# A change to a kernel

A Trainium2 kernel in raw Bass. Each change is traced through the code before it is run; then its result is given, and at the end why.

## The inputs

From the reference program:

~~~python
kernel_name = 'mk_gps_d1_gnn_r8_8b9cd9'
~~~

The reference program's inputs, by name, type and shape:

~~~text
x: float32 [6250, 512]
src: int32 [100000]
dst: int32 [100000]
L0_gnn_W_self: float32 [512, 512]
L0_gnn_W_neigh: float32 [512, 512]
L0_gnn_bias: float32 [512]
L0_gnn_gamma: float32 [512]
L0_gnn_beta: float32 [512]
L0_mix_w_qkv: float32 [1536, 512]
L0_mix_w_out: float32 [512, 512]
L0_mix_b_out: float32 [512]
L0_ffn_gate_w: float32 [8, 512]
L0_ffn_gate_b: float32 [8]
L0_ffn_sw1: float32 [2, 256, 512]
L0_ffn_sb1: float32 [2, 256]
L0_ffn_sw2: float32 [2, 512, 256]
L0_ffn_sb2: float32 [2, 512]
L0_ffn_rw1: float32 [8, 256, 512]
L0_ffn_rb1: float32 [8, 256]
L0_ffn_rw2: float32 [8, 512, 256]
L0_ffn_rb2: float32 [8, 512]
~~~

## The kernel

This version passes the check below. Parts that the changes do not touch are left out, as marked.

~~~python
from contextlib import ExitStack
import concourse.bass as bass
from concourse import mybir
ALU = mybir.AluOpType
ACT = mybir.ActivationFunctionType
AX_X = mybir.AxisListType.X
F32 = mybir.dt.float32
F16 = mybir.dt.float16
I32 = mybir.dt.int32
U32 = mybir.dt.uint32
N, D = 6250, 512
E_EDGES = 100000
T = 125
NT = N // T
G = 2
NG = NT // G
GT = G * T
KC = D // 128
SLOTS = 17
SPAN = SLOTS * 128
EPAD = E_EDGES + SPAN
EP, EC = 125, E_EDGES // 125
NE, FE = 8, 256
NS = 2
# ... lines 25 to 30 stand in the diff
SPLIT = 9
NEWTON = 3
# ... lines 33 to 36 left out
KVQ, SN, GW, W1, W2, HB, MH, KBOUND = range(8)
FFB = 4 * KC * FE
HELD = 4
OVER = NS + NE - HELD
def gps_layer_kernel(nc, x, edges, dst_flat, w_kv, w_q, w_sn, w_out, w_gate, w_1, w_2, b_1, b_2, rows, gate_b, out):
    table = nc.dram_tensor("table", [N, 2 * D], F16).ap()
    xnt = nc.dram_tensor("xnt", [NG, 128, 2 * KC * GT], F16).ap()
    x2d = nc.dram_tensor("x2d", [NG, 128, G * D], F32).ap()
# ... lines 45 to 51 stand in the diff
            return ctx.enter_context(nc.sbuf_tensor(name, shape, dt))
        names = """
            dst_in kv_in q_in sn_in wg_in ff_in0 ff_in1 small_in wout_in
            consts iota_set ident_set
            mx_done mx_turned mx_spread mx_scale w_conv_hi w_conv_lo ff_out ff_back
# ... lines 57 to 61 left out
            xt_in xg_in q_ps q_neg q_exp q_relu q_phi q_u den_ps q_den q_rec q_hat q_hi q_lo
            e_in0 e_in1 gathered_a0 gathered_a1 gathered_b0 gathered_b1 onehot0 onehot1
# ... lines 64 to 70 stand in the diff
        sem = {n: ctx.enter_context(nc.semaphore(n)) for n in names}
        def pair(name):
# ... lines 73 to 75 left out
        blocks = sb("Wff", [128, NS + NE + 1, FFB], F16)
        Wff = blocks[:, 1:NS + NE + 1]
# ... lines 78 to 84 stand in the diff
        beta_bc = sb("beta_bc", [128, D], F32)
        gateb_bc = sb("gateb_bc", [128, NE], F32)
        ident = sb("ident", [128, 128], F32)
        blk = sb("blk", [128, 128], F32)
        ones = sb("ones", [128, 1], F32)
        ones16 = sb("ones16", [128, 1], F16)
        half = sb("half", [128, 1], F32)
        tiny = sb("tiny", [128, 1], F32)
        zeros16 = sb("zeros16", [1, D], F16)
# ... lines 94 to 97 left out
        ohs = sb("ohs", [128, SLOTS * T + SLOTS * T % 2], F16)
        ohc = [sb(f"ohc{j}", [128, T], F16) for j in range(G)]
        no_nodes = ohs[:, 0:2 * NE * CAP // 128].bitcast(I32)
        after = ohs[0:T, 0:2 * 3 * 2 * NT].bitcast(F32).rearrange("p (r n) -> p r n", r=3)
        row2 = ohs[0:T, 2 * 6 * NT:2 * 6 * NT + 2 * 64].bitcast(F32).rearrange("p (r n) -> p r n", r=4)
        mx = sb("mx", [128, 24], F32)
        mg = sb("mg", [128, 8], F32)
# ... lines 105 to 118 left out
        dg = sb("dg", [T, 2, 2], F32)
# ... lines 120 to 128 left out
        chosen = sb("chosen", [T, 2, NE], F16)
        before = sb("before", [T, NE], F16)
        place = sb("place", [T, 2, NE], F32)
# ... lines 132 to 138 stand in the diff
        pos = pos_all[0:T]
        yi = [sb(f"yi{b}", [128, 4], I32) for b in range(2)]
# ... lines 141 to 144 left out
        idx = sb("idx", [128, 4], I32)
        sched2 = sb("sched2", [T, 16], I32)
        RING = SLOTS * 2 * D // 2
        region1 = sb("region1", [128, RING], F32)
        ring = [over[:, 0:2 * RING].rearrange("p (s n) -> p s n", s=SLOTS),
                region1[:, :].bitcast(F16).rearrange("p (s n) -> p s n", s=SLOTS)]
# ... lines 151 to 157 stand in the diff
            v = region[0:parts, at[0]:at[0] + words]
            at[0] += words
            assert at[0] <= region.shape[1]
            return v if dt == F32 else v.bitcast(dt)
# ... lines 162 to 174 left out
        ysb = carve(region1, 2 * D).rearrange("p (c n) -> p c n", c=2)
# ... lines 176 to 179 left out
        region2 = sb("region2", [128, 11168], F32)
# ... lines 181 to 191 left out
        d_i = first_i.bitcast(I32)
        junk = carve(region2, EC)
        n_i = junk.bitcast(I32)
        diag = carve(region2, 8, parts=8)
        largest = carve(region2, 1, parts=8)
        thr_col = carve(region2, 1)
# ... lines 198 to 203 stand in the diff
        xTg = carve(region2, 2 * KC * GT, F16).rearrange("p (s k n) -> p s k n", s=2, k=KC)
        qe = carve(region2, KC * GT).rearrange("p (k n) -> p k n", k=KC)
        hh = carve(region2, G * D)
        qr = hh[:, 0:KC * GT].rearrange("p (k n) -> p k n", k=KC)
        hh = hh[0:T, :].rearrange("p (j n) -> p j n", j=G)
        qh = carve(region2, 2 * KC * GT, F16).rearrange("p (s k n) -> p s k n", s=2, k=KC)
# ... lines 210 to 223 left out
        bank = [ctx.enter_context(nc.psum_tensor(f"bank{b}", [128, 512], F32)) for b in range(8)]
# ... lines 225 to 245 left out
        raw_sn = region2[:, 4096:8192]
        halves_sn = [slice(h * KC * D, (h + 1) * KC * D) for h in range(2)]
        wlist = [(raw_k, Wk.rearrange("p s k n -> p s (k n)"), KVQ),
# ... lines 249 to 255 stand in the diff
        edge_row = bank[2][0:1, 128:128 + NT + 2]
        def of_ff(b, h):
            lo = h * half_ff
            return Wff[:, b, lo:lo + half_ff].rearrange("p (s n) -> p s n", s=2)
        wmm = nc.tensor.matmul
# ... lines 261 to 264 left out
        def past(i):
            return not isinstance(i, int) or i > 0
        def of(eng, value):
            return value if isinstance(value, int) else eng.to_reg(value)
        block = ctx.enter_context(nc.Block())
        @block.sync
        def _(sp):
            def nodes(i):
                for j in range(G):
                    if past(i):
                        sp.wait_ge(sem["ln_out"], 2 * i + j - 1)
                    sp.dma_start(xa[j][0:T16], x[bass.ds(i * GT + j * T, T16), :]).then_inc(pair("x_in")[j], 16)
                    sp.dma_start(xa[j][T16:T], x[bass.ds(i * GT + j * T + T16, T - T16), :]).then_inc(pair("x_in")[j], 16)
# ... lines 278 to 285 left out
            sp.dma_start(raw_q, w_q).then_inc(sem["q_in"], 16)
# ... lines 287 to 293 stand in the diff
            sp.dma_start(raw_sn, w_sn).then_inc(sem["sn_in"], 16)
# ... lines 295 to 314 left out
            for n in range(OVER):
# ... lines 316 to 319 left out
                part = slice(b * FFB, (b + 1) * FFB)
# ... lines 321 to 323 left out
            def edge_steps(g, j):
# ... lines 325 to 327 left out
                lo = sp.value_load(rounds[0:1, j, bass.ds(g, 1)], min_val=0, max_val=4000)
                hi = sp.value_load(rounds[0:1, j, bass.ds(g + 1, 1)], min_val=1, max_val=4000)
                with sp.Fori(lo, hi) as r:
# ... lines 331 to 333 left out
                    off = nc.s_assert_within((first + (r - lo) * SPAN) * 2, 0, 2 * E_EDGES,
# ... lines 335 to 354 left out
                sp.dma_start(x2d[bass.ds(i, 1), :, :].rearrange("a p n -> (a p) n"), x2_all.rearrange("p j n -> p (j n)")).then_inc(sem["x2_out"], 16)
# ... lines 356 to 358 left out
                sp.dma_start(table2[bass.ds(i * G * 128, G * 128), :].rearrange("(j p) n -> p j n", j=G), tab2_all).then_inc(sem["rows2_out"], 16)
                sp.wait_ge(sem["tt_sb"], 2 * i + 2)
                sp.dma_start(x2t[bass.ds(i, 1), :, :].rearrange("a p n -> (a p) n"), tT.rearrange("p s k n -> p (s k n)")).then_inc(sem["x2t_out"], 16)
# ... lines 362 to 379 left out
            group(NG - 2, NG - 3, NG - 1, None)
# ... lines 381 to 414 stand in the diff
            def load_turned(i, b, used=True):
                if used:
                    sp.wait_ge(sem["d_f1"], 2 * i - 2)
                sp.dma_start(tTd[b].rearrange("p s k n -> p (s k n)"), x2t[bass.ds(i, 1), :, :].rearrange("a p n -> (a p) n")).then_inc(pair("dt_in")[b], 16)
            def load_x2(i, b, used=True):
                if used:
                    sp.wait_ge(sem["d_res"], 2 * i - 2)
                sp.dma_start(acc[b].rearrange("p j n -> p (j n)"), x2d[bass.ds(i, 1), :, :].rearrange("a p n -> (a p) n")).then_inc(pair("dx_in")[b], 16)
# ... lines 423 to 434 left out
        def _(pool):
            pool.memset(ident[:], 0.0).then_inc(sem["ident_set"], 1)
            pool.memset(blk[:], 0.0).then_inc(sem["ident_set"], 1)
            pool.wait_ge(sem["ident_set"], 2)
            pool.affine_select(out=ident[:], in_=ident[:], compare_op=ALU.not_equal, fill=1.0, base=0,
                               pattern=[[-1, 128]], channel_multiplier=1).then_inc(sem["ident_set"], 1)
            for h in range(2):
                pool.wait_ge(sem["ident_set"], 3 + h)
                pool.memset(blk[64 * h:64 * h + 64, 64 * h:64 * h + 64], 1.0).then_inc(sem["ident_set"], 1)
            pool.wait_ge(sem["ident_set"], 5)
            pool.iota(iota_i[:], [[1, T]], base=0, channel_multiplier=0).then_inc(sem["ident_set"], 1)
            pool.memset(tri[:], 1.0).then_inc(sem["ident_set"], 1)
# ... lines 447 to 455 stand in the diff
                    pool.dma_start(table[bass.ds(i * GT + j * T, T), :], tab[b][j]).then_inc(pair("tab_out")[j], 16)
# ... lines 457 to 488 left out
            pool.indirect_dma_start(
                out=d_i[0:NT + 1, :], out_offset=None, in_=dst_flat[0:E_EDGES].rearrange("(p c) -> p c", p=EP),
                in_offset=bass.IndirectOffsetOnAxis(ap=start_i[0:NT + 1, :].bitcast(U32), axis=0),
            ).then_inc(sem["edge_rows"], 16)
            rows_b(1, 1)
            with pool.Fori(1, (NG - 3) // 2) as m:
                for b in range(2):
# ... lines 496 to 501 stand in the diff
                lo = pool.value_load(rounds[0:1, j, bass.ds(g, 1)], min_val=0, max_val=4000)
                hi = pool.value_load(rounds[0:1, j, bass.ds(g + 1, 1)], min_val=1, max_val=4000)
                with pool.Fori(lo, hi) as r:
                    edges_in, rows_free = pool.to_reg((r + 1) * 16), pool.to_reg(r + 1)
                    pool.wait_ge(sem["consts"], 1)
                    pool.wait_ge(pair("e_in")[j], edges_in)
                    pool.wait_ge(pair("agg_half")[j], rows_free)
                    for s in range(SPLIT):
                        pool.indirect_dma_start(
                            out=ring[j][:, s, :], out_offset=None, in_=table,
                            in_offset=bass.IndirectOffsetOnAxis(ap=ebuf[j][:, 2 * s:2 * s + 1].bitcast(U32), axis=0),
                        ).then_inc(pair("gathered_a")[j], 16)
                    pool.wait_ge(sem["consts"], 1)
                    pool.wait_ge(pair("agg_ps")[j], rows_free)
                    for s in range(SPLIT, SLOTS):
                        pool.indirect_dma_start(
# ... lines 518 to 533 stand in the diff
            pool.wait_ge(sem["xt_out"], 16 * NG)
# ... lines 535 to 541 stand in the diff
            gathers(2, 1)
# ... lines 543 to 555 stand in the diff
                for c in range(2):
                    rows_free = of(pool, 2 * r - 1 + c)
                    pool.wait_ge(sem["consts"], 1)
                    if past(r):
                        pool.wait_ge(sem["ct_ps"], rows_free)
                    pool.indirect_dma_start(
                        out=tg[:, c, :], out_offset=None, in_=table2,
                        in_offset=bass.IndirectOffsetOnAxis(ap=idx[:, 2 * turn + c:2 * turn + c + 1].bitcast(U32), axis=0),
                    ).then_inc(sem["g_in"], 16)
            pool.wait_ge(sem["sched2_set"], 1)
            total = pool.value_load(sched2[0:1, NE:NE + 1], min_val=2 * NE, max_val=400)
            pool.wait_ge(sem["ix_in"], 16)
# ... lines 568 to 573 left out
                    pool.wait_ge(sem["consts"], 1)
                    pool.wait_ge(sem["ix_in"], list_in)
# ... lines 576 to 578 left out
            pool.wait_ge(sem["consts"], 1)
            pool.wait_ge(sem["y_st"], all_out)
            last_in = pool.to_reg((total + 1) // 2 * 64 + 32)
            pool.wait_ge(sem["consts"], 1)
            pool.wait_ge(sem["g_in"], last_in)
            pool.wait_ge(sem["x2_out"], 16 * NG)
            pool.wait_ge(sem["x2t_out"], 16 * NG)
            for k in range(NS):
                pool.dma_start(sb2[:, k, :], b_2[NE + k:NE + k + 1, :].partition_broadcast(T)).then_inc(sem["b2_in"], 16)
            def chosen_rows(i, b, used=True):
# ... lines 589 to 593 left out
                pool.wait_ge(sem["consts"], 1)
                pool.wait_ge(sem["yi_set"], slots_in)
                for j in range(G):
                    for k in range(2):
                        pool.indirect_dma_start(
                            out=yr[b][:, j, k, :], out_offset=None, in_=yd,
                            in_offset=bass.IndirectOffsetOnAxis(ap=yi[b][:, 2 * j + k:2 * j + k + 1].bitcast(U32), axis=0),
                        ).then_inc(pair("yg_in")[b], 16)
            pool.wait_ge(sem["pos_set"], 2)
# ... lines 603 to 609 left out
        def _(act):
# ... lines 611 to 678 left out
            act.wait_ge(sem["disp_set"], 1)
            act.dma_start(yd[MINS * CH:MAXS * CH, :].rearrange("(p r) (h n) -> p (r h) n", p=128, h=2),
                          no_nodes.bitcast(F32)[:, None, 0:D // 2].broadcast_to([128, (MAXS - MINS) * CH // 128 * 2, D // 2])).then_inc(sem["yd_zero"], 16)
# ... lines 682 to 695 left out
                        act.wait_ge(sem["rows2_out"], 16 * i)
# ... lines 697 to 703 left out
                        act.wait_ge(sem["x2t_out"], 16 * i)
                    act.activation(tT[:, :, :, both(j)], parts16(j, T), ACT.Copy).then_inc(sem["tt_sb"], 1)
            def gate(i):
                act.wait_ge(sem["gate_dve"], GATE_STEPS * i + 6)
                if past(i):
                    act.wait_ge(sem["gate_dve"], GATE_STEPS * (i - 1) + 11)
# ... lines 710 to 752 left out
            act.wait_ge(sem["agg_end"], NT)
            act.wait_ge(sem["sched2_set"], 1)
# ... lines 755 to 759 left out
            def step(e, r):
# ... lines 761 to 769 left out
                if past(r):
                    act.wait_ge(sem["cp_ps"], 2 * r + 1)
                act.activation(hTc[:, 0], gelc, ACT.Copy, scale=sg[:, HB:HB + 1]).then_inc(sem["c_hi"], 1)
            def store_rows(n):
# ... lines 774 to 780 stand in the diff
                hi = act.value_load(sched2[0:1, e + 1:e + 2], min_val=2 * e + 2, max_val=400)
                step(e, lo)
                if e:
                    store_rows(lo)
                with act.Fori(lo + 1, hi) as r:
# ... lines 786 to 808 left out
            act.wait_ge(sem["x2_out"], 16 * NG)
            act.wait_ge(sem["rows2_out"], 16 * NG)
            act.wait_ge(sem["x2t_out"], 16 * NG)
# ... lines 812 to 819 left out
        def _(pe):
            pe.wait_ge(sem["consts"], 8)
            pe.wait_ge(sem["ident_set"], 6)
            pe.wait_ge(sem["disp_set"], 4)
# ... lines 824 to 834 left out
            def turn(i, b):
# ... lines 836 to 917 left out
            for p in range(KC):
                last = wmm(bank[1][:, p:p + 1], kacc[:, 128 * p:128 * p + 128], ones[0:T, :], start=True, stop=True, skip_group_check=True)
# ... lines 920 to 922 left out
            for p in range(KC):
                c = slice(128 * p, 128 * p + 128)
# ... lines 925 to 945 stand in the diff
                            pe.wait_ge(pair("gathered_b")[j], (r + 1) * (16 * (SLOTS - SPLIT)))
                        for part in range(2):
                            last = wmm(bank[6][0:T, :], oh[j][:, s, :], ring[j][:, s, part * D:(part + 1) * D],
                                       start=False, stop=False, skip_group_check=True)
                            if s == SPLIT and part == 0:
                                last.then_inc(pair("ring_in")[j], 1)
                        if s == SPLIT - 1:
                            last.then_inc(pair("agg_half")[j], 1)
                    last.then_inc(pair("agg_ps")[j], 1)
                wmm(bank[6][0:T, 0:1], zeros16[0:1, 0:T], zeros16[0:1, 0:1], start=False, stop=True, skip_group_check=True).then_inc(sem["agg_end"], 1)
# ... lines 956 to 973 left out
                pe.wait_ge(sem["gate_dve"], GATE_STEPS * i + 9)
# ... lines 975 to 981 left out
            def group(i, prev, nxt):
# ... lines 983 to 995 left out
                    pe.wait_ge(sem["gate_dve"], GATE_STEPS * (prev - 1) + 12)
# ... lines 997 to 1001 left out
                for j in range(G):
# ... lines 1003 to 1013 left out
                    if j == 0:
                        if prev is not None:
                            turn_normalised(prev)
                            pe.wait_ge(sem["tt_sb"], 2 * prev + 2)
                        for c in range(2):
                            pe.wait_ge(sem["q_u"], 4 * i + 2 * c + 2)
                            for k in range(2):
# ... lines 1021 to 1027 stand in the diff
                pe.wait_ge(sem["mh_done"], 1)
                pe.wait_ge(sem["q_hi"], 2 * i + 2)
# ... lines 1030 to 1049 left out
                group(i, i - 1, i + 1)
            group(NG - 1, NG - 2, None)
# ... lines 1052 to 1060 stand in the diff
                pe.nop().then_inc(sem["rows_landed"], 1)
                if past(r):
                    pe.wait_ge(sem["ct_act"], r)
                    pe.wait_ge(sem["ct_dve"], r)
                for c in range(2):
                    for part in range(2):
# ... lines 1067 to 1082 left out
            def project(e, n):
                pe.wait_ge(sem["c_hi"], n)
                pe.wait_ge(sem["c_lo"], n)
                for j in range(2):
                    pe.wait_ge(sem["y_sb"], 2 * n + j)
                    for c in range(2):
                        m = slice(128 * j, 128 * j + 128)
# ... lines 1090 to 1092 left out
            turn_rows(0)
            for e in range(NE):
# ... lines 1095 to 1101 stand in the diff
                    project(e - 1, lo)
                with pe.Fori(lo + 1, hi) as r:
# ... lines 1104 to 1155 left out
        def _(dve):
            tt, ts, stt = dve.tensor_tensor, dve.tensor_scalar, dve.scalar_tensor_tensor
            for t, v in ((ones, 1.0), (ones16, 1.0), (half, -0.5), (tiny, 1e-8), (zeros16, 0.0), (ones16w, 1.0), (mx, 0.0), (before, 0.0)):
                dve.memset(t[:], v).then_inc(sem["consts"], 1)
            dve.memset(no_nodes, 0).then_inc(sem["disp_set"], 1)
            dve.memset(pos_all[:], 0).then_inc(sem["pos_set"], 1)
            dve.wait_ge(sem["pos_set"], 1)
            for n, loaded in enumerate(("kv_in", "q_in")):
                dve.wait_ge(sem[loaded], 16)
                dve.tensor_reduce(mx[:, n:n + 1], wlist[n][0], AX_X, ALU.max, apply_absolute_value=True).then_inc(sem["mx_done"], 1)
            dve.wait_ge(sem["mx_done"], 2)
            dve.tensor_reduce(mg[:, KVQ:KVQ + 1], mx[:, 0:2], AX_X, ALU.max).then_inc(sem["mx_done"], 1)
            dve.wait_ge(sem["ident_set"], 6)
            dve.tensor_copy(iota_f[:], iota_i[:]).then_inc(sem["iota_set"], 1)
            dve.wait_ge(sem["iota_set"], 1)
            dve.tensor_copy(iota_e[:], iota_f[:, 0:NE]).then_inc(sem["iota_set"], 1)
            dve.wait_ge(sem["iota_set"], 2)
            ts(eoff[:], iota_e[:], float(CAP), None, ALU.mult).then_inc(sem["disp_set"], 1)
            dve.wait_ge(sem["ident_set"], 9)
            dve.tensor_copy(ident16[:], ident[:]).then_inc(sem["disp_set"], 1)
            dve.tensor_copy(tri16[:], tri[:]).then_inc(sem["disp_set"], 1)
# ... lines 1177 to 1183 stand in the diff
                dve.tensor_reduce(largest[0:cols, :], bank[b][0:cols, 0:128], AX_X, ALU.max).then_inc(sem["mx_done"], 1)
                dve.wait_ge(sem["mx_done"], (4, 20, 21)[n - 1])
                ts(diag[0:cols, 0:cols], ident[0:cols, 0:cols], largest[0:cols, :], None, ALU.mult).then_inc(sem["mx_spread"], 1)
# ... lines 1187 to 1190 left out
            def scales(cols, sm, n):
                ts(ma[:, cols], ma[:, cols], 2.0 ** -40, None, ALU.max).then_inc(sm, 1)
                dve.wait_ge(sm, n + 1)
                ts(mp[:, cols].bitcast(I32), ma[:, cols].bitcast(I32), 0x7F800000, None, ALU.bitwise_and).then_inc(sm, 1)
                dve.wait_ge(sm, n + 2)
                ts(sg[:, cols].bitcast(I32), mp[:, cols].bitcast(I32), -1.0, float((127 + 14 + 127) << 23), ALU.mult, ALU.add).then_inc(sm, 1)
# ... lines 1197 to 1205 left out
                    dve.wait_ge(sem["consts"], 1)
# ... lines 1207 to 1211 left out
            def normal(i, src, ready, done, f):
                base = NORM_STEPS * i
# ... lines 1214 to 1218 left out
                    dve.wait_ge(sem["consts"], 1)
# ... lines 1220 to 1259 left out
            def rows_b(i):
# ... lines 1261 to 1267 left out
                if i == MAX_AT:
                    dve.wait_ge(sem["mx_done"], 17)
                    for grp in (W1, W2):
                        dve.tensor_reduce(mg[:, grp:grp + 1], of_halves[:, grp - W1, :], AX_X, ALU.max).then_inc(sem["mx_done"], 1)
                if i == CONV0 + 4:
                    dve.wait_ge(sem["wout_in"], 32)
                    tt(beta_bc[0:T, :], beta_bc[0:T, :], Mf[0:T, 0, :], ALU.add).then_inc(sem["beta_set"], 1)
# ... lines 1275 to 1278 left out
                    low_ff(i - 1 - CONV0, 1)
                if i == 1:
# ... lines 1281 to 1287 stand in the diff
                    edge_count()
                    dve.wait_ge(sem["ff_in0"], 32 * first_ff)
                if ABS0 <= i < ABS0 + NS + NE:
# ... lines 1291 to 1293 left out
                    dve.tensor_reduce(of_halves[:, :, b], raw_ff[b], AX_X, ALU.max, apply_absolute_value=True).then_inc(sem["mx_done"], 1)
# ... lines 1295 to 1326 left out
                dve.wait_ge(sem["iota_set"], 4)
# ... lines 1328 to 1404 left out
            def onehots(g, j):
                t = 2 * g + j
                made_in = pair("onehot")[j]
                lo = dve.value_load(rounds[0:1, j, bass.ds(g, 1)], min_val=0, max_val=4000)
                hi = dve.value_load(rounds[0:1, j, bass.ds(g + 1, 1)], min_val=1, max_val=4000)
                value = of(dve, 4 + t)
                dve.wait_ge(sem["consts"], 1)
                dve.wait_ge(sem["iota_set"], value)
                with dve.Fori(lo, hi) as r:
                    dve.wait_ge(pair("e_in")[j], (r + 1) * 16)
                    dve.wait_ge(pair("agg_ps")[j], r + 1)
                    tt(oh[j], iota_f[:, None, :].broadcast_to([128, SLOTS, T]),
                       ebuf[j][:, 1:2 * SLOTS:2][:, :, None].broadcast_to([128, SLOTS, T]), ALU.is_equal).then_inc(made_in, 1)
                    dve.wait_ge(made_in, 6 * r + 1)
                    with nc.allow_low_precision("counts of at most 17 are whole numbers in float16"):
                        tt(halves, oh[j][:, 0:8, :], oh[j][:, 8:16, :], ALU.add).then_inc(made_in, 1)
                        for n, left in enumerate((4, 2, 1)):
                            made = of(dve, 6 * r + 2 + n)
                            dve.wait_ge(sem["consts"], 1)
                            dve.wait_ge(made_in, made)
                            tt(halves[:, 0:left, :], halves[:, 0:left, :], halves[:, left:2 * left, :], ALU.add).then_inc(made_in, 1)
                        made = of(dve, 6 * r + 5)
                        dve.wait_ge(sem["consts"], 1)
                        dve.wait_ge(made_in, made)
                        tt(ohc[j][:], halves[:, 0, :], oh[j][:, SLOTS - 1, :], ALU.add).then_inc(made_in, 1)
# ... lines 1430 to 1439 stand in the diff
            dve.wait_ge(sem["ctx_ps"], 2 * NG + 1)
            dve.wait_ge(sem["beta_set"], 1)
            for b in range(2, KC):
                ts(Mf[:, b, :], bank[4 + b][:, :], sv[:, S_CX:S_CX + 1], None, ALU.mult).then_inc(sem["cx_sb"], 1)
            dve.wait_ge(sem["ksum_ps"], 1)
            ts(ksum[:], bank[1][:, 0:KC], 1e-30, None, ALU.max).then_inc(sem["ksum_sb"], 1)
            dve.wait_ge(sem["ksum_sb"], 1)
# ... lines 1447 to 1456 stand in the diff
               ALU.mult).then_inc(sem["ctx_sb"], 1)
            for p in range(KC):
                dve.wait_ge(sem["m_ps"], p + 1)
                ts(Mf[:, p, :], bank[2 + p][:, :], kinv[:, p:p + 1], None, ALU.mult).then_inc(sem["mf_set"], 1)
            dve.wait_ge(sem["mf_set"], KC)
            dve.tensor_reduce(mg[:, MH:MH + 1], Mf.rearrange("p k n -> p (k n)"), AX_X, ALU.max,
                              apply_absolute_value=True).then_inc(sem["mf_max"], 1)
# ... lines 1464 to 1468 left out
            scales(slice(MH, MH + 1), sem["mh_scale"], 0)
# ... lines 1470 to 1474 left out
            dve.memset(x2_all[96:128], 0.0).then_inc(sem["x2_pad"], 1)
            dve.memset(tab2_all[96:128], 0.0).then_inc(sem["x2_pad"], 1)
            dve.wait_ge(sem["x2_pad"], 2)
# ... lines 1478 to 1481 left out
            def gate(i):
                done, base = sem["gate_dve"], GATE_STEPS * i
# ... lines 1484 to 1487 left out
                dve.wait_ge(sem["consts"], 1)
# ... lines 1489 to 1492 left out
                dve.wait_ge(sem["consts"], 1)
# ... lines 1494 to 1502 left out
                dve.wait_ge(done, base + 8)
                tt(chosen[:], choice[:, :, 0, :], choice[:, :, 1, :], ALU.add).then_inc(done, 1)
                dve.wait_ge(sem["gate_exp"], 4 * i + 4)
                dve.reciprocal(gs[:, :, 2:3], gs[:, :, 1:2]).then_inc(done, 1)
                dve.wait_ge(done, base + 10)
                tt(wk[:, bass.ds(2 * i, 2), :], ew[:], gs[:, :, 2:3].broadcast_to([T, G, 2]), ALU.mult).then_inc(done, 1)
            def places(i):
                done, base = sem["gate_dve"], GATE_STEPS * i
                dve.wait_ge(sem["pos_ps"], i + 1)
                tt(place[:], bank[3][0:T, 0:16].rearrange("p (j e) -> p j e", j=G),
                   eoff[0:T, None, :].broadcast_to([T, G, NE]), ALU.add).then_inc(done, 1)
                dve.wait_ge(done, base + 12)
                tt(placed[:], choice[:], place[:, :, None, :].broadcast_to([T, G, 2, NE]), ALU.mult).then_inc(done, 1)
# ... lines 1516 to 1530 stand in the diff
                    dve.wait_ge(sem["q_ps"], 2 * i + c + 1)
                    if past(i):
                        dve.wait_ge(sem["q_lo"], 2 * i)
                        dve.wait_ge(sem["q_hi"], 2 * i)
                    ts(qe[:, cc, :], two(4 + c), sv[:, S_Q:S_Q + 1], 0.0, ALU.mult, ALU.min).then_inc(sem["q_neg"], 1)
                for j in range(G):
                    dve.wait_ge(sem["mt_hi"], 2 * i + j + 1)
                    tt(mT[:, 1, :, both(j)], four(2 + j), mT[:, 0, :, both(j)], ALU.subtract).then_inc(sem["mt_lo"], 1)
                for c in range(2):
# ... lines 1540 to 1542 left out
                    tt(qe[:, cc, :], qe[:, cc, :], qr[:, cc, :], ALU.add).then_inc(sem["q_phi"], 1)
# ... lines 1544 to 1579 left out
                        dve.wait_ge(sem["x2_out"], 16 * i)
# ... lines 1581 to 1602 left out
            stepped = sem["cnt_step"]
            dve.wait_ge(sem["agg_end"], NT)
            dve.wait_ge(sem["cnt_ps"], 1)
# ... lines 1606 to 1610 left out
            dve.wait_ge(sem["gate_dve"], GATE_STEPS * NG)
# ... lines 1612 to 1617 left out
            for e in range(1, NE):
                dve.wait_ge(stepped, n)
                ts(P1, P0, float(e * CAP), SH[:, e - 1:e], ALU.is_ge, ALU.mult).then_inc(stepped, 1)
                dve.wait_ge(stepped, n + 1)
                tt(P2, P2, P1, ALU.add).then_inc(stepped, 1)
                n += 2
            a, b, d = KA, KB, 1
            while d < NE + 1:
                dve.wait_ge(stepped, n)
                dve.tensor_copy(b[:, 0:d], a[:, 0:d]).then_inc(stepped, 1)
                tt(b[:, d:NE + 1], a[:, d:NE + 1], a[:, 0:NE + 1 - d], ALU.add).then_inc(stepped, 1)
                a, b, d, n = b, a, 2 * d, n + 2
# ... lines 1630 to 1635 stand in the diff
            def turned_rows(r):
                dve.wait_ge(sem["ct_ps"], 2 * r + 2)
                if past(r):
                    dve.wait_ge(sem["ch_ps"], r)
                dve.tensor_copy(tTc[:, :, :, 128:256], parts16(3, 128)).then_inc(sem["ct_dve"], 1)
            def made(e, n):
                for j in range(2):
                    dve.wait_ge(sem["cp_ps"], 2 * n + j)
                    dve.wait_ge(sem["y_st"], n * 16)
                    stt(ysb[:, j, :], bank[4 + j][:, :], sv[:, S_W2:S_W2 + 1], b2bc[:, e, :], ALU.mult, ALU.add).then_inc(sem["y_sb"], 1)
# ... lines 1646 to 1649 left out
            for e in range(NE):
                lo = dve.value_load(sched2[0:1, e:e + 1], min_val=2 * e, max_val=400) if e else 0
# ... lines 1652 to 1664 left out
            def combine(i, b):
# ... lines 1666 to 1673 left out
                for k in range(2):
                    for j in range(G):
                        if k:
                            dve.wait_ge(sem["d_y"], 4 * i + j + 1)
                        stt(x2b[:, j, :], yr[b][0:T, j, k, :], wcur[b][:, 2 * j + k:2 * j + k + 1], x2b[:, j, :], ALU.mult, ALU.add).then_inc(sem["d_y"], 1)
                for j in range(G):
# ... lines 1680 to 1683 left out
                    stt(res[b][0:T, j, :], bank[2 + 2 * b + j][0:T, :], sv[0:T, S_W2:S_W2 + 1], x2b[:, j, :], ALU.mult, ALU.add).then_inc(sem["d_res"], 1)
            combine(0, 0)
            combine(1, 1)
            with dve.Fori(1, NG // 2) as m:
# ... lines 1688 to 1694 stand in the diff
    import concourse.bacc as bacc
    from concourse.bass_utils import run_bass_kernel_spmd
# ... lines 1697 to 1729 left out
~~~

## The check

Each version is built for the chip and then run in the instruction-level simulator with its race detector on. The run must end, and the outputs must be finite and agree with the reference within bounds. A version can fail by a data race, a semaphore race, a deadlock, NaN or inf, wrong values, a read of memory that it has not written, or a refusal by the build. The simulator fills memory that was never written with NaN and refuses most reads of bytes that still belong to an earlier tile.

## Change 1, to the kernel above

~~~diff
--- before.py
+++ after.py
@@ -25,6 +25,7 @@
 FC = (NS + NE) * FE // 128
 CH = 256
 CAP = -(-N // CH) * CH
+COLS = NE * CAP // 128
 MINS = -(-2 * N // CH)
 MAXS = 2 * N // CH + 2 * NE
 T16 = T // 16 * 16
@@ -45,7 +46,6 @@
     table2 = nc.dram_tensor("table2", [NT * 128, 2 * D], F16).ap()
     x2t = nc.dram_tensor("x2t", [NG, 128, 2 * KC * GT], F16).ap()
     ffd = nc.dram_tensor("ffd", [128, OVER * FFB], F16).ap()
-    slots = nc.dram_tensor("slots", [NE * CAP, 1], I32).ap()
     yd = nc.dram_tensor("yd", [MAXS * CH, D], F32).ap()
     with ExitStack() as ctx:
         def sb(name, shape, dt):
@@ -64,7 +64,7 @@
             deg_step ring_in0 ring_in1 agg_half0 agg_half1 agg_ps0 agg_ps1 agg_end mean_sb
             mt_ps mt_hi mt_lo h_ps h_sb h_step h_gam h_res att_ps x2_sb z_step
             tn_sb tn_hi tn_lo tt_ps tt_sb gate_ps gate_dve gate_exp pos_ps
-            rows2_out x2t_out x2_out scat slots_out yd_zero disp_set pos_set x2_pad cnt_ps cnt_step sched2_set
+            rows2_out x2t_out x2_out slot_oh slot_ps idx_set yd_zero disp_set pos_set x2_pad cnt_ps cnt_step sched2_set
             b2_in ix_in g_in ix_taken rows_landed ct_ps ct_act ct_dve ch_ps c_gelu c_hi c_lo cp_ps y_sb y_st
             sb2_sum dt_in0 dt_in1 dx_in0 dx_in1 yi_set yg_in0 yg_in1 d_f1 d_gelu d_hi d_lo d_f2 d_y d_res d_out0 d_out1
         """.split()
@@ -78,7 +78,6 @@
         Mh = blocks[:, 0].rearrange("p (s k n) -> p s k n", s=2, k=KC)
         over = Wff[:, HELD:].rearrange("p b n -> p (b n)")
         Wg = sb("Wg", [128, 2, KC, NE], F16)
-        wgf = sb("wgf", [128, KC * NE], F32)
         b1 = sb("b1", [128, FC], F32)
         bias_bc = sb("bias_bc", [128, D], F32)
         gamma_bc = sb("gamma_bc", [128, D], F32)
@@ -132,7 +131,12 @@
         placed = sb("placed", [T, 2, 2, NE], F32)
         posf = sb("posf", [T, 2, 2], F32)
         posi = sb("posi", [T, 2, 2], I32)
-        tok = sb("tok", [T, 2], I32)
+        posc = sb("posc", [T, 2, 2], F32)
+        posr = sb("posr", [T, 2, 2], F32)
+        tok = sb("tok", [128, 2], I32)
+        own = sb("own", [128, 1], F32)
+        tile_row = sb("tile_row", [128, 2], F32)
+        counted = sb("counted", [T, 1], F32)
         eoff = sb("eoff", [128, NE], F32)
         wk = sb("wk", [T, NT, 2], F32)
         pos_all = sb("pos_all", [128, NT, 2], I32)
@@ -151,7 +155,14 @@
         oh = [held[:, 0:SLOTS * T].rearrange("p (s n) -> p s n", s=SLOTS)
               for held in (over[:, 2 * RING:2 * RING + SLOTS * T + SLOTS * T % 2], ohs)]
         halves = over[:, OVER * FFB - SLOTS // 2 * T:].rearrange("p (s n) -> p s n", s=SLOTS // 2)
-        assert 2 * RING + SLOTS * T <= (OVER - 1) * FFB <= OVER * FFB - SLOTS // 2 * T
+        spare = 2 * RING + SLOTS * T + SLOTS * T % 2
+        iota_c = over[0:T, spare:spare + COLS]
+        slot_c = over[0:T, spare + COLS:spare + 5 * COLS].rearrange("p (j k n) -> p j k n", j=G, k=2)
+        slot_p = over[0:T, spare + 5 * COLS:spare + 5 * COLS + 8 * 128].rearrange("p (j k v n) -> p j k v n", j=G, k=2, v=2)
+        assert spare + 5 * COLS + 8 * 128 <= OVER * FFB - SLOTS // 2 * T
+        idx_all = ohs[:, 1200:1200 + 2 * COLS].bitcast(I32)
+        iota_n = ohs[:, 0:2 * COLS].bitcast(I32)
+        assert 2 * 6 * NT + 2 * 4 * 64 <= 1200 and 1200 + 2 * COLS <= SLOTS * T
         at = [0]
         def carve(region, n, dt=F32, parts=128):
             words = n if dt == F32 else n // 2
@@ -198,6 +209,7 @@
         start_row = carve(region2, 2)
         start_i = carve(region2, 1).bitcast(I32)
         start_n = carve(region2, 1)
+        wgf = carve(region2, KC * NE)
         all_ones = tri[0:8, :]
         at[0] = 0
         xg = carve(region2, G * D, parts=T).rearrange("p (j n) -> p j n", j=G)
@@ -249,7 +261,7 @@
                  (raw_q, Wq[:].rearrange("p s k n -> p s (k n)"), KVQ),
                  (raw_sn[:, halves_sn[0]], Wsn[:].rearrange("p s k n -> p s (k n)")[:, :, halves_sn[0]], SN),
                  (raw_sn[:, halves_sn[1]], Wsn[:].rearrange("p s k n -> p s (k n)")[:, :, halves_sn[1]], SN),
-                 (wgf[:], Wg[:].rearrange("p s k n -> p s (k n)"), GW)]
+                 (wgf, Wg[:].rearrange("p s k n -> p s (k n)"), GW)]
         NW = len(wlist)
         ABS0, MAX_AT, SN_AT, CONV0 = 2, 12, 13, 14
         edge_col = bank[2][0:NT + 1, 128:129]
@@ -287,7 +299,7 @@
             nodes(0)
             sp.dma_start(d_i[0:EP, :], dst_flat[0:E_EDGES].rearrange("(p c) -> p c", p=EP)).then_inc(sem["dst_in"], 16)
             sp.dma_start(n_i[0:EP, :], dst_flat[1:E_EDGES + 1].rearrange("(p c) -> p c", p=EP)).then_inc(sem["dst_in"], 16)
-            sp.dma_start(wgf[:], w_gate).then_inc(sem["wg_in"], 16)
+            sp.dma_start(wgf, w_gate).then_inc(sem["wg_in"], 16)
             for b in range(2):
                 load_ff(b)
             nodes(1)
@@ -381,34 +393,40 @@
             store_normalised(NG - 2)
             for b in range(OVER):
                 sp.wait_ge(sem["agg_end"], NT if b == OVER - 1 else NT - 1)
+                if b == OVER - 2:
+                    break
                 part = slice(b * FFB, (b + 1) * FFB)
                 sp.dma_start(over[:, part], ffd[:, part]).then_inc(sem["ff_back"], 16)
             store_x2(NG - 1)
             store_normalised(NG - 1)
             sp.wait_ge(sem["agg_end"], NT)
+            sp.wait_ge(sem["slot_ps"], NG)
+            part = slice((OVER - 2) * FFB, OVER * FFB)
+            sp.dma_start(over[:, part], ffd[:, part]).then_inc(sem["ff_back"], 16)
+            sp.wait_ge(sem["agg_end"], NT)
             sp.wait_ge(sem["sched2_set"], 1)
-            sp.wait_ge(sem["scat"], 64 * NG)
+            sp.wait_ge(sem["idx_set"], 1)
             for e in range(NE):
                 lo = sp.value_load(sched2[0:1, e:e + 1], min_val=2 * e, max_val=400) if e else 0
                 hi = sp.value_load(sched2[0:1, e + 1:e + 2], min_val=2 * e + 2, max_val=400)
                 if e == 0:
-                    sp.dma_start(idx[:, 0:2], slots[0:CH, :].rearrange("(p c) o -> p (c o)", p=128)).then_inc(sem["ix_in"], 16)
+                    sp.dma_start(idx[:, 0:2], idx_all[:, 0:2]).then_inc(sem["ix_in"], 16)
                 with sp.Fori(lo if e else 1, hi) as r:
                     taken, landed = sp.to_reg(r), sp.to_reg(r + 1)
                     sp.wait_ge(sem["sched2_set"], 1)
                     sp.wait_ge(sem["ix_taken"], taken)
                     sp.wait_ge(sem["rows_landed"], landed)
-                    off = nc.s_assert_within((r - lo) * CH + e * CAP, e * CAP, (e + 1) * CAP - CH,
+                    off = nc.s_assert_within((r - lo) * 2 + e * (CAP // 128), e * (CAP // 128), (e + 1) * (CAP // 128) - 2,
                                               skip_runtime_bounds_check_because="an expert has tokens / CH steps, rounded up")
                     turn = nc.s_assert_within((r & 1) * 2, 0, 2, skip_runtime_bounds_check_because="r & 1 is 0 or 1")
-                    sp.dma_start(idx[:, bass.ds(turn, 2)], slots[bass.ds(off, CH), :].rearrange("(p c) o -> p (c o)", p=128)).then_inc(sem["ix_in"], 16)
+                    sp.dma_start(idx[:, bass.ds(turn, 2)], idx_all[:, bass.ds(off, 2)]).then_inc(sem["ix_in"], 16)
             for n in range(2):
                 taken, landed = sp.to_reg(hi + n), sp.to_reg(hi + n + 1)
                 sp.wait_ge(sem["sched2_set"], 1)
                 sp.wait_ge(sem["ix_taken"], taken)
                 sp.wait_ge(sem["rows_landed"], landed)
                 turn = nc.s_assert_within((hi + n & 1) * 2, 0, 2, skip_runtime_bounds_check_because="r & 1 is 0 or 1")
-                sp.dma_start(idx[:, bass.ds(turn, 2)], slots[0:CH, :].rearrange("(p c) o -> p (c o)", p=128)).then_inc(sem["ix_in"], 16)
+                sp.dma_start(idx[:, bass.ds(turn, 2)], idx_all[:, 0:2]).then_inc(sem["ix_in"], 16)
             sp.wait_ge(sem["x2_out"], 16 * NG)
             sp.wait_ge(sem["rows2_out"], 16 * NG)
             sp.wait_ge(sem["x2t_out"], 16 * NG)
@@ -447,9 +465,7 @@
             pool.wait_ge(sem["ident_set"], 7)
             pool.affine_select(out=tri[:], in_=tri[:], compare_op=ALU.is_ge, fill=0.0, base=-1,
                                pattern=[[1, 128]], channel_multiplier=-1).then_inc(sem["ident_set"], 1)
-            pool.iota(tok[:], [[128, 2]], base=-G * 128, channel_multiplier=1).then_inc(sem["ident_set"], 1)
-            pool.wait_ge(sem["disp_set"], 1)
-            pool.dma_start(slots.rearrange("(p c) o -> p (c o)", p=128), no_nodes).then_inc(sem["slots_out"], 16)
+            pool.iota(tok[:], [[128, 2]], base=0, channel_multiplier=1).then_inc(sem["ident_set"], 1)
             def tabs(i, b):
                 for j in range(G):
                     pool.wait_ge(sem["xn_lo"], 2 * i + j + 1)
@@ -496,6 +512,8 @@
                     rows_b(2 * m + b, b)
             rows_b(NG - 3, 0)
             rows_b(NG - 2, 1, False)
+            pool.wait_ge(sem["yd_zero"], 16)
+            pool.iota(iota_n, [[1, COLS]], base=0, channel_multiplier=0).then_inc(sem["ident_set"], 1)
             for j in range(G):
                 pool.wait_ge(pair("tab_out")[j], 16 * NG)
             def gathers(g, j):
@@ -518,16 +536,6 @@
                             out=ring[j][:, s, :], out_offset=None, in_=table,
                             in_offset=bass.IndirectOffsetOnAxis(ap=ebuf[j][:, 2 * s:2 * s + 1].bitcast(U32), axis=0),
                         ).then_inc(pair("gathered_b")[j], 16)
-            def dispatch(i):
-                placed_in = of(pool, GATE_STEPS * i + 17)
-                pool.wait_ge(sem["consts"], 1)
-                pool.wait_ge(sem["gate_dve"], placed_in)
-                for j in range(G):
-                    for k in range(2):
-                        pool.indirect_dma_start(
-                            out=slots, out_offset=bass.IndirectOffsetOnAxis(ap=posi[:, j, k:k + 1].bitcast(U32), axis=0),
-                            in_=tok[:, j:j + 1], in_offset=None,
-                        ).then_inc(sem["scat"], 16)
             pool.wait_ge(sem["sched_set"], 1)
             pool.wait_ge(sem["ff_out"], 16 * OVER)
             gathers(0, 0)
@@ -535,7 +543,6 @@
             pool.wait_ge(sem["ctx_ps"], 2 * NG + 1)
             pool.wait_ge(sem["ksum_ps"], 1)
             gathers(0, 1)
-            pool.wait_ge(sem["slots_out"], 16)
             gathers(1, 0)
             gathers(1, 1)
             gathers(2, 0)
@@ -543,13 +550,9 @@
             with pool.Fori(2, NG - 1) as i:
                 gathers(i + 1, 0)
                 gathers(i + 1, 1)
-                dispatch(i - 2)
-            dispatch(NG - 3)
             pool.wait_ge(sem["agg_end"], NT)
             for e in range(NE):
                 pool.dma_start(b2bc[:, e, :], b_2[e:e + 1, :].partition_broadcast(128)).then_inc(sem["b2_in"], 16)
-            dispatch(NG - 2)
-            dispatch(NG - 1)
             pool.wait_ge(sem["agg_end"], NT)
             pool.wait_ge(sem["rows2_out"], 16 * NG)
             def rows_of(r, turn):
@@ -774,7 +777,7 @@
                 act.wait_ge(sem["y_sb"], 2 * n + 3)
                 off = nc.s_assert_within((n - 1) * CH, 0, (MAXS - 1) * CH,
                                           skip_runtime_bounds_check_because="there are no more than MAXS steps")
-                act.dma_start(yd[bass.ds(off, CH), :].rearrange("(p c) n -> p c n", p=128), ysb).then_inc(sem["y_st"], 16)
+                act.dma_start(yd[bass.ds(off, CH), :].rearrange("(c p) n -> p c n", p=128), ysb).then_inc(sem["y_st"], 16)
             turned_rows(0)
             for e in range(NE):
                 lo = act.value_load(sched2[0:1, e:e + 1], min_val=2 * e, max_val=400) if e else 0
@@ -925,21 +928,30 @@
                 for k in range(KC):
                     last = wmm(bank[0][:, c], Wv[:, k, c], Mf[:, k, c], start=(k == 0), stop=(k == KC - 1), skip_group_check=True)
             last.then_inc(sem["cs_ps"], 1)
+            wmm(bank[7][:, :], zeros16[0:1, 0:128], zeros16[0:1, :], start=True, stop=False, skip_group_check=True)
             pe.wait_ge(sem["ctx_sb"], 1)
             pe.wait_ge(sem["wout_in"], 32)
             for p in range(KC):
                 wmm(bank[2 + p][:, :], ctxT[:, p, :], WoutT[:, p, :], start=True, stop=True).then_inc(sem["m_ps"], 1)
-            def aggregate(g, j):
+            def slot_list(i):
+                pe.wait_ge(sem["slot_oh"], 12 * i + 12)
+                for j in range(G):
+                    for k in range(2):
+                        for v in range(2):
+                            last = wmm(bank[7][:, 0:COLS], slot_p[:, j, k, v, :], slot_c[:, j, k, :], start=False, stop=False, skip_group_check=True)
+                last.then_inc(sem["slot_ps"], 1)
+            def aggregate(g, j, listed=None):
                 t = 2 * g + j
                 lo = pe.value_load(rounds[0:1, j, bass.ds(g, 1)], min_val=0, max_val=4000)
                 hi = pe.value_load(rounds[0:1, j, bass.ds(g + 1, 1)], min_val=1, max_val=4000)
                 if past(t):
                     pe.wait_ge(sem["mean_sb"], t)
                 wmm(bank[6][0:T, :], zeros16[0:1, 0:T], zeros16[0:1, :], start=True, stop=False, skip_group_check=True)
-                wmm(bank[7][0:T, 0:1], zeros16[0:1, 0:T], zeros16[0:1, 0:1], start=True, stop=False, skip_group_check=True)
+                if listed is not None:
+                    slot_list(listed)
                 with pe.Fori(lo, hi) as r:
                     pe.wait_ge(pair("onehot")[j], 6 * r + 6)
-                    wmm(bank[7][0:T, 0:1], ohc[j][:], ones16[:], start=False, stop=False, skip_group_check=True)
+                    wmm(bank[7][0:T, COLS:COLS + 1], ohc[j][:], ones16[:], start=False, stop=False, skip_group_check=True)
                     pe.wait_ge(pair("gathered_a")[j], (r + 1) * (16 * SPLIT))
                     for s in range(SLOTS):
                         if s == SPLIT:
@@ -1021,7 +1033,9 @@
                                 last = wmm(two(c)[:, k, :], blk[:], qe[:, 2 * c + k, :], start=True, stop=True)
                             last.then_inc(sem["den_ps"], 1)
                         if nxt is not None:
-                            aggregate(nxt, 0)
+                            aggregate(nxt, 0, prev - 1 if prev is not None and past(prev) else None)
+                        else:
+                            slot_list(prev - 1)
                         if prev is not None:
                             pe.wait_ge(sem["mt_lo"], 2 * i + 2)
                             gate(prev)
@@ -1052,9 +1066,11 @@
             turn_normalised(NG - 1)
             pe.wait_ge(sem["gate_dve"], GATE_STEPS * (NG - 2) + 12)
             gate(NG - 1)
+            slot_list(NG - 2)
             places(NG - 1)
             pe.wait_ge(sem["gate_dve"], GATE_STEPS * NG)
             wmm(bank[2][0:T, 0:NE], ones16w[0:T, 0:T], before[:], start=True, stop=True).then_inc(sem["cnt_ps"], 1)
+            slot_list(NG - 1)
             pe.wait_ge(sem["sched2_set"], 1)
             def turn_rows(r):
                 pe.wait_ge(sem["g_in"], (r + 1) * 32)
@@ -1095,7 +1111,7 @@
                 lo = pe.value_load(sched2[0:1, e:e + 1], min_val=2 * e, max_val=400) if e else 0
                 hi = pe.value_load(sched2[0:1, e + 1:e + 2], min_val=2 * e + 2, max_val=400)
                 if e == HELD:
-                    pe.wait_ge(sem["ff_back"], 16 * OVER)
+                    pe.wait_ge(sem["ff_back"], 16 * (OVER - 1))
                 hidden(e, lo)
                 turn_rows(lo + 1)
                 if e:
@@ -1177,7 +1193,7 @@
             dve.wait_ge(sem["disp_set"], 4)
             dve.memset(all_ones, 1.0).then_inc(sem["disp_set"], 1)
             ts(thr[:, 0:NT + 1], iota_f[:, 0:NT + 1], float(T), None, ALU.mult).then_inc(sem["iota_set"], 1)
-            ts(thr_col[0:T, :], tok[:, 0:1], float(G * 128), float(T), ALU.add, ALU.mult).then_inc(sem["iota_set"], 1)
+            ts(thr_col[:, :], tok[:, 0:1], float(T), None, ALU.mult).then_inc(sem["iota_set"], 1)
             def spread(n):
                 dve.wait_ge(sem["mx_turned"], 2 * n - 1)
                 b, c0, cols = ((2, KVQ, 1), (2, SN, 5), (1, MH, 1))[n - 1]
@@ -1281,7 +1297,7 @@
                     dve.wait_ge(sem["sn_in"], 32)
                     dve.tensor_reduce(mg[:, SN:SN + 1], raw_sn, AX_X, ALU.max, apply_absolute_value=True).then_inc(sem["mx_done"], 1)
                     dve.wait_ge(sem["wg_in"], 16)
-                    dve.tensor_reduce(mg[:, GW:GW + 1], wgf[:], AX_X, ALU.max, apply_absolute_value=True).then_inc(sem["mx_done"], 1)
+                    dve.tensor_reduce(mg[:, GW:GW + 1], wgf, AX_X, ALU.max, apply_absolute_value=True).then_inc(sem["mx_done"], 1)
                     dve.wait_ge(sem["small_in"], 80)
                     dve.tensor_reduce(mg[:, HB:HB + 1], b1[:], AX_X, ALU.max, apply_absolute_value=True).then_inc(sem["mx_done"], 1)
                 if i == ABS0:
@@ -1430,10 +1446,11 @@
                 ts(iota_f[:], iota_f[:], float(T), None, ALU.add).then_inc(sem["iota_set"], 1)
             def means(g, j):
                 dve.wait_ge(sem["agg_end"], 2 * g + j + 1)
-                ts(dg[:, j, 0:1], bank[7][0:T, 0:1], 1.0, None, ALU.max).then_inc(sem["deg_step"], 1)
-                dve.wait_ge(sem["deg_step"], 4 * g + 2 * j + 1)
+                stt(dg[:, j, 0:1], bank[7][0:T, COLS:COLS + 1], counted[:], ones[0:T, :], ALU.subtract, ALU.max).then_inc(sem["deg_step"], 1)
+                dve.wait_ge(sem["deg_step"], 6 * g + 3 * j + 1)
                 dve.reciprocal(dg[:, j, 1:2], dg[:, j, 0:1]).then_inc(sem["deg_step"], 1)
-                dve.wait_ge(sem["deg_step"], 4 * g + 2 * j + 2)
+                dve.tensor_copy(counted[:], bank[7][0:T, COLS:COLS + 1]).then_inc(sem["deg_step"], 1)
+                dve.wait_ge(sem["deg_step"], 6 * g + 3 * j + 3)
                 if past(g):
                     dve.wait_ge(sem["mt_ps"], 2 * g)
                 ts(mean[:, j, :], bank[6][0:T, :], dg[:, j, 1:2], None, ALU.mult).then_inc(sem["mean_sb"], 1)
@@ -1447,10 +1464,16 @@
             dve.reciprocal(kinv[:], ksum[:]).then_inc(sem["ksum_sb"], 1)
             dve.wait_ge(sem["ksum_sb"], 2)
             dve.wait_ge(sem["disp_set"], 5)
-            dve.wait_ge(sem["slots_out"], 16)
             dve.wait_ge(sem["yd_zero"], 16)
             dve.wait_ge(sem["ff_out"], 16 * OVER)
             dve.wait_ge(sem["sched_set"], 1)
+            dve.tensor_copy(own[:], tok[:, 0:1]).then_inc(sem["disp_set"], 1)
+            dve.memset(counted[:], 0.0).then_inc(sem["disp_set"], 1)
+            dve.memset(tile_row[:, 0:1], -G * 128.0).then_inc(sem["disp_set"], 1)
+            dve.memset(tile_row[:, 1:2], 128.0 - G * 128).then_inc(sem["disp_set"], 1)
+            dve.wait_ge(sem["ident_set"], 10)
+            dve.tensor_copy(iota_c, iota_n[0:T, :]).then_inc(sem["disp_set"], 1)
+            dve.wait_ge(sem["disp_set"], 10)
             onehots(0, 0)
             dve.wait_ge(sem["cs_ps"], 1)
             tt(ctxT, bank[0][:, :].rearrange("p (k n) -> p k n", k=KC), blk[:, None, :].broadcast_to([128, KC, 128]),
@@ -1516,15 +1539,26 @@
                 dve.wait_ge(done, base + 13)
                 dve.tensor_reduce(posf[:], placed[:], AX_X, ALU.add).then_inc(done, 1)
                 dve.wait_ge(done, base + 14)
+                ts(posi[:], posf[:], 1.0 / 128, -0.5 + 1.0 / 256, ALU.mult, ALU.add).then_inc(done, 1)
+                dve.tensor_copy(pos[:, bass.ds(2 * i, 2), :], posf[:]).then_inc(done, 1)
+                tt(before[:], before[:], chosen[:, 0, :], ALU.add).then_inc(done, 1)
+                dve.wait_ge(done, base + 17)
+                dve.tensor_copy(posc[:], posi[:]).then_inc(done, 1)
+                tt(before[:], before[:], chosen[:, 1, :], ALU.add).then_inc(done, 1)
+                dve.wait_ge(done, base + 18)
+                stt(posr[:], posc[:], -128.0, posf[:], ALU.mult, ALU.add).then_inc(done, 1)
                 if past(i):
-                    dve.wait_ge(sem["scat"], 64 * i)
-                dve.tensor_copy(posi[:], posf[:]).then_inc(done, 1)
-                dve.tensor_copy(pos[:, bass.ds(2 * i, 2), :], posf[:]).then_inc(done, 1)
-                ts(tok[:], tok[:], G * 128, None, ALU.add).then_inc(done, 1)
-                tt(before[:], before[:], chosen[:, 0, :], ALU.add).then_inc(done, 1)
-                dve.wait_ge(done, base + 18)
-                tt(before[:], before[:], chosen[:, 1, :], ALU.add).then_inc(done, 1)
-                assert GATE_STEPS == 19
+                    dve.wait_ge(sem["slot_oh"], 12 * i)
+                ts(tile_row[:], tile_row[:], G * 128.0, None, ALU.add).then_inc(done, 1)
+                dve.wait_ge(done, base + 21)
+                if past(i):
+                    dve.wait_ge(sem["slot_ps"], i)
+                for j in range(G):
+                    for k in range(2):
+                        ts(slot_c[:, j, k, :], iota_c, posc[:, j, k:k + 1], None, ALU.is_equal).then_inc(sem["slot_oh"], 1)
+                        ts(slot_p[:, j, k, 0, :], iota_c[:, 0:128], posr[:, j, k:k + 1], own[0:T, :], ALU.is_equal, ALU.mult).then_inc(sem["slot_oh"], 1)
+                        ts(slot_p[:, j, k, 1, :], iota_c[:, 0:128], posr[:, j, k:k + 1], tile_row[0:T, j:j + 1], ALU.is_equal, ALU.mult).then_inc(sem["slot_oh"], 1)
+                assert GATE_STEPS == 21
             def group(i, prev, nxt):
                 for c in range(2):
                     cc = slice(2 * c, 2 * c + 2)
@@ -1630,6 +1664,8 @@
             dve.wait_ge(stepped, n)
             dve.tensor_copy(pos[:].rearrange("p t k -> p (t k)"), P2).then_inc(sem["pos_set"], 1)
             dve.tensor_copy(sched2[:, 0:NE + 1], a[:, 0:NE + 1]).then_inc(sem["sched2_set"], 1)
+            dve.wait_ge(sem["slot_ps"], NG)
+            dve.tensor_copy(idx_all, bank[7][:, 0:COLS]).then_inc(sem["idx_set"], 1)
             dve.wait_ge(sem["agg_end"], NT)
             dve.wait_ge(sem["b2_in"], 16 * NE)
             dve.wait_ge(sem["sched2_set"], 1)
@@ -1688,7 +1724,7 @@
                 for b in range(2):
                     combine(2 * m + b, b)
             combine(NG - 1, 0)
-GATE_STEPS = 19
+GATE_STEPS = 21
 NORM_STEPS = 6 + 3 * NEWTON
 def kernel(**inputs):
     import numpy as np
~~~

### Trace

1. Hunks, in order.
- `COLS` = 8·6400/128 = 400. The DRAM tensor `slots` goes. `scat` and `slots_out` become `slot_oh`, `slot_ps`, `idx_set`.
- `wgf` moves into `region2`. New: `posc`, `posr`, `own`, `tile_row`, `counted`; `tok` grows to 128 partitions.
- `iota_c`, `slot_c`, `slot_p` are views of `over`; `idx_all` and `iota_n` are views of `ohs`.
- SP: reload of `over` split, last two blocks after `slot_ps`; `idx` loaded from `idx_all`.
- Pool: `tok` base 0, new iota into `iota_n` after `yd_zero`, `dispatch` removed.
- ACT: `yd` stored as `(c p)`.
- PE: `bank[7]` zeroed once; `slot_list` accumulates into columns 0:400; degree moves to column 400; `ff_back` count lowered.
- DVE: `thr_col` on 128 partitions, `means` subtracts `counted`, five set-up ops, `places` builds one-hots, `GATE_STEPS` 21, copy into `idx_all`.

2. Space in `over`. FFB = 4·4·256 = 4096, OVER = 6, total 24576. 2·RING = 17408; SLOTS·T = 2125, plus 1, so `spare` = 19534. End: 19534 + 2000 + 1024 = 22558 ≤ 24576 − 1000 = 23576. The range lies in blocks 4 (16384:20480) and 5. In `ohs` (2126 elements): 600 + 512 = 1112 ≤ 1200, and 2000 ≤ 2125. Both asserts hold. The carve total of `region2` is in lines left out.

3. Reload of `over`. The loop issues b = 0..3 and breaks at b = 4; one DMA then covers blocks 4 and 5 after `slot_ps` ≥ 25. Five DMAs give 80, and PE waits for 16·(OVER−1) = 80. `slot_ps` ≥ 25 follows the last PE read of `slot_c` and `slot_p`, which waited on `slot_oh` ≥ 300, so all DVE reads of `iota_c` are done too.

4. First write of `iota_c`. It lands on `over` bytes; `dve.wait_ge(sem["ff_out"], 16 * OVER)` stands before it. Source `iota_n` is written on Pool after `yd_zero` ≥ 16, which ends the DMA read of `no_nodes` (`ohs[:, 0:800]`, the same bytes). `ident_set`: 2 memsets, select, 2 memsets, iota, memset, select, `tok` iota give 9; the new iota gives 10, and DVE waits for 10. `disp_set`: 5 + 5 = 10, matching its wait. Does `iota_n` clobber `after` (0:600) or `row2` (600:728)? Their uses are in lines left out.

5. `gate_dve` counts in `places`. Reduce reaches base+14; `posi` 15, `pos` 16, `before` 17, wait 17; `posc` 18, `before` 19, wait 18; `posr` 20; `tile_row` 21, wait 21. That matches 21. `tile_row` starts at (−256, −128): trip 0 gives (0, 128), trip 24 gives (6144, 6272). These are multiples of 128 below 49·128+1, exact in float16. `slot_oh` ≥ 12i covers the earlier reads of `tile_row`; `slot_ps` ≥ i covers PE's reads of the one-hots.

6. Values. `posf`/128 − 0.5 + 1/256 for `posf` = 128c + r lies in c − 0.496 .. c + 0.496, so rounding to nearest gives c. Under truncation r = 0 gives c − 1. The Trainium skill does not say which conversion applies; this stays open. `own` + `tile_row` gives row j·128 + 256i + p of `table2`; slot 128c + r sits at `idx_all[r, c]`, agreeing with the `(c p)` store.

7. Order of `slot_list`. Group 2 calls `aggregate(3, 0, 0)`; group i lists i − 2; group 24 lists 22; the tail lists 23 and 24. Total 25 increments. `slot_list(i−2)` needs `places(i−2)` on DVE, whose `pos_ps` comes from PE's `places`, placed in lines left out; no cycle shows in the printed lines.

8. `bank[7]` zeroing. The new `start=True` matmul over all of `bank[7]` follows `cs_ps`. Does DVE still read that bank? `ts(Mf[:, b, :], bank[4 + b]...)` with b = 3 reads `bank[7]` and increments `cx_sb`. The `cs_ps` matmuls read `Mf[:, k, c]` for all k, so they need `cx_sb`; that wait is in lines 920 to 922, left out. Not counted as a fault. With no later `start` in that bank, both groups accumulate on disjoint columns, and `counted` removes the running degree: tile 0 subtracts 0, later tiles the prior total. `deg_step` runs 3 per tile: g = 0, j = 1 waits 4 and 6.

9. `bank[7]` within the loop. `means` reads column 400 after `agg_end` ≥ t+1 and increments `mean_sb` after both reads (wait on 6g+3j+3). In `aggregate`, `slot_list` follows `pe.wait_ge(sem["mean_sb"], t)`, so it is ordered after `means` of tile t−1, and `agg_end` t+1 comes from a later matmul. The Trainium skill, page "TensorE: Matmul & The Clock Gate", states matmuls start and end in program order, which closes the other direction.

10. `bank[7]` at the end. In group 24 `nxt` is None, so `slot_list(22)` runs without the `mean_sb` wait of `aggregate`. The last `means` (tiles 48, 49) follow `agg_end` 49 and 50. Could they overlap? The turns of `mean` for group 24 must wait for `mean_sb`; `slot_list(22)` stands in the j == 0 branch. DVE's `group` waits `mt_hi` for both j before the `q_phi` step, and PE waits `q_u` ≥ 4i+2c+2 before this branch ends; `mt_hi` 50 derives from the turned `mean` of tile 49. So `means` of tile 49 is complete, given the usual chain in omitted lines. The copy to `idx_all` follows `slot_ps` ≥ 25.

11. `idx_all` write. It overlays `oh[1]`, read by PE until `agg_end` 50; DVE waits `agg_end` ≥ NT earlier. SP waits `idx_set` ≥ 1. Unfilled slots read 0, a valid row. Does the expert phase write `bank[7]` before the copy? `turn_rows(0)` waits `g_in`, which follows `ix_in`, which follows `idx_set`.

12. Removed waits. Pool's `dispatch` waited on `gate_dve`; the later waits on `agg_end` and `rows2_out` remain. `slots_out` guarded `no_nodes`, still guarded by `yd_zero`. `tok` has no writer left after its iota.

13. Operands. `thr_col[:, :]` and `tok` are both 128 partitions. `stt` has one PSUM input, SBUF inputs from partition 0. The two pointer scalars `posr` and `own` are both float32. The `idx` DMA is SBUF to SBUF, int32 on both sides, with a dynamic free offset up to 398. `wgf` in `region2`: whether it overlaps `raw_sn` (4096:8192) or another early load depends on carve sizes left out; it follows `start_n` in the first layout.

14. Weighing. No printed line shows a certain fault. Open: placement of `wgf`, `iota_n` against `after` and `row2`, the rounding in `posi`. The riskiest new access is PE writing `bank[7]` in `slot_list` beside DVE's reads in `means`, closed by `pe.wait_ge(sem["mean_sb"], t)`. A race on aliased bytes ranks first if anything fails; the forecast is a pass.

Verdict before the run: it passes the check (chance of passing: 57 in 100).

### Result

The version passed the check. It also gave the right result on a Trainium2 chip.

## Why change 1 passed

A near version failed with a data race:

~~~text
RaceCondition: Single-core race (core 0)
WRITE(counted) without proper synchronization with prior op READ(counted) which is DVE instruction #495, but this WRITE is only synchronized with DVE instructions through #493.
Prior Instruction I-9580 : DVE TensorScalarPtr wait:S[agg_end]>=1 out=[dt.float32@dg_set:[[4, 125], [1, 1]]] in=[dt.float32@bank7_set+400:[[512, 125], [1, 1]], dt.float32@counted_set:[[1, 125], [1, 1]], dt.float32@ones_set:[[1, 125], [1, 1]]] op0=AluOpType.subtract reverse0=False op1=AluOpType.max reverse1=False apply_transpose=False is_tensor_scalar_addr=False is_scalar_tensor_tensor=True is_tensor_tensor_scan=False negate_second_output=False  update:S[deg_step]++1
[cut]
~~~

From that version to this one (the hunks that bear on the fault; 3 others are left out):

~~~diff
--- before.py
+++ after.py
@@ -1448,7 +1448,7 @@
                 dve.wait_ge(sem["agg_end"], 2 * g + j + 1)
                 stt(dg[:, j, 0:1], bank[7][0:T, COLS:COLS + 1], counted[:], ones[0:T, :], ALU.subtract, ALU.max).then_inc(sem["deg_step"], 1)
+                dve.wait_ge(sem["deg_step"], 6 * g + 3 * j + 1)
+                dve.reciprocal(dg[:, j, 1:2], dg[:, j, 0:1]).then_inc(sem["deg_step"], 1)
                 dve.tensor_copy(counted[:], bank[7][0:T, COLS:COLS + 1]).then_inc(sem["deg_step"], 1)
-                dve.wait_ge(sem["deg_step"], 6 * g + 3 * j + 2)
-                dve.reciprocal(dg[:, j, 1:2], dg[:, j, 0:1]).then_inc(sem["deg_step"], 1)
                 dve.wait_ge(sem["deg_step"], 6 * g + 3 * j + 3)
                 if past(g):
~~~

The change carries the degree as a running sum in column 400 of `bank[7]`, so `counted` is read and then rewritten by VectorE inside each `means`. That is the tightest spot. `stt(dg[:, j, 0:1], ..., counted[:], ...)` reads it and raises `deg_step` to 6g+3j+1. The line `dve.wait_ge(sem["deg_step"], 6 * g + 3 * j + 1)` stands before `dve.tensor_copy(counted[:], ...)`, so the write starts after the read has completed. The wait on 6g+3j+3 then orders that write before the next tile's read; for g = 0 the waits are 1 and 3, then 4 and 6.

The near version put the copy directly after the `stt`, with no wait between them. Its message names that pair: WRITE(counted) against READ(counted) by I-9580, the instruction that waits on `agg_end` >= 1, which is tile 0.

The rule comes from the message: a write after a read, both on VectorE, needs a wait or an explicit drain between them, and queue order does not count. The Trainium skill, page "VectorE: DVE Perf Modes", measures same-engine staleness for read-after-write, and no chip run of the near version is shown. The kernel before the change had no `counted`, so the pair is new.

The trace in hindsight. The forecast held. Step 8 counted the `deg_step` waits rightly (4 and 6 for g = 0, j = 1) but never tested the read and rewrite of `counted`, the pair that failed in the near version; step 14 named `bank[7]` as riskiest instead. The range "`row2` (600:728)" in step 4 is right, because the slice ends at `2 * 6 * NT + 2 * 64` = 728 in float16 elements, which hold 64 float32. Steps 2, 4, 7, 8, 10 and 13 rested on left-out lines. The pass, with the chip run, settles the `posi` rounding, the `wgf` placement and the `iota_n` overlap for these inputs.

To carry over. When a change adds a running value that one engine reads and then overwrites in the same loop body, check for a semaphore wait between the read and the write, and between the write and the next trip's read, even though both are on VectorE.
